# A change to a kernel

A Trainium2 kernel in raw Bass. Each change is traced through the code before it is run; then its result is given, and at the end why.

## The inputs

The reference program's inputs, by name, type and shape:

~~~text
L0_attn_x: float32 [16, 256, 128]
L0_attn_w_qkv: float32 [128, 384]
L0_attn_w_out: float32 [128, 128]
L0_attn_b_out: float32 [128]
L0_attn_proj: float32 [16, 8, 32]
L0_ffn_router_w: float32 [8, 128]
L0_ffn_router_b: float32 [8]
L0_ffn_temperature: float32 [1]
L0_ffn_wg: float32 [8, 128, 256]
L0_ffn_wp: float32 [8, 128, 256]
L0_ffn_wo: float32 [8, 256, 128]
~~~

## The kernel

This version passes the check below. Parts that the changes do not touch are left out, as marked.

~~~python
from contextlib import ExitStack
import concourse.bass as bass
from concourse import mybir
F32 = mybir.dt.float32
I32 = mybir.dt.int32
ALU = mybir.AluOpType
ACT = mybir.ActivationFunctionType
AX_X = mybir.AxisListType.X
P = 128
LN_EPS = 1e-5
DEN_EPS = 1e-6
GATE_EPS = 1e-8
SINKHORN_ITERS = 3
EXP_LN_TABLE = "natural_log_exp_and_others"
def build_program(nc, x, wqT, wkT, wv, w_out, b_out, proj, router_wT, router_b, temperature, w_expert, out):
    D = wv.shape[0]
    NT = x.shape[1] // D
    NB = NT // 2
    HEADS, F = 16, proj.shape[1]
    HD = D // HEADS
    E = router_wT.shape[1]
    FF = w_expert.shape[2] // 3
    FC = FF // P
    FEAT = HEADS * F
    CH = FEAT // P
    HC = HEADS // CH
    VC = HC * HD
    AUG = VC + HC
    TOPK = 2
    ST = 256
    SLOT_TILES = (NT * P * TOPK - E) // ST + E
    GROUP = 4
    NG = NT // GROUP
    RING = 8
    ROUTED = 2
    LINKS = 8
    EARLY = 8
    slots_x = nc.dram_tensor("slots_x", [SLOT_TILES * ST, D], F32, kind="Internal").ap()
    slots_y = nc.dram_tensor("slots_y", [SLOT_TILES * ST, D], F32, kind="Internal").ap()
    with ExitStack() as ctx:
        def sb(name, shape, dt=F32):
            return ctx.enter_context(nc.sbuf_tensor(name, shape, dt))
        def sem(name):
            return ctx.enter_context(nc.semaphore(name))
        ident = sb("ident", [P, P])
# ... lines 46 to 54 left out
        acc = sb("acc", [P, NT, D])
# ... lines 56 to 82 left out
        W = NT * E
# ... lines 84 to 94 left out
        weight = [sb(f"weight{k}", [P, NT]) for k in range(TOPK)]
# ... lines 96 to 101 left out
        past = sb("past", [P, SLOT_TILES, E])
        expert_f = sb("expert_f", [P, SLOT_TILES])
        expert_i = sb("expert_i", [P, SLOT_TILES], I32)
        w_up = [sb(f"w_up{i}", [P, 2 * FF]) for i in range(2)]
        w_down = [sb(f"w_down{i}", [P, FF]) for i in range(2)]
        x_tile = [sb(f"x_tile{i}", [P, 2, D]) for i in range(2)]
        xT_tile = [sb(f"xT_tile{i}", [P, ST]) for i in range(2)]
        gate_act = [sb(f"gate_act{i}", [P, FC * ST]) for i in range(2)]
        hidden = [sb(f"hidden{i}", [P, FC, ST]) for i in range(2)]
        y_tile = [sb(f"y_tile{i}", [P, 2, D]) for i in range(2)]
        y_back = sb("y_back", [P, RING, TOPK, D])
        bank = [ctx.enter_context(nc.psum_tensor(f"bank{i}", [P, 512], F32)) for i in range(8)]
        V_BANK, Z_BANK, QT_BANK, KV_BANK, ROUTE_BANK = 0, 1, 5, 6, 7
        ND = CH * AUG
# ... lines 116 to 130 left out
        attT_ready, attT_copied, proj_ready, acc_added = (
            sem(n) for n in ("attT_ready", "attT_copied", "proj_ready", "acc_added"))
# ... lines 133 to 137 left out
        gates_exped, mask_ready, counts_ready, slots_ready, experts_ready = (
            sem(n) for n in ("gates_exped", "mask_ready", "counts_ready", "slots_ready", "experts_ready"))
        scattered = sem("scattered")
        w_up_landed = [sem(f"w_up_landed{i}") for i in range(2)]
        w_down_landed = [sem(f"w_down_landed{i}") for i in range(2)]
        rows_landed = [sem(f"rows_landed{i}") for i in range(2)]
        y_stored = [sem(f"y_stored{i}") for i in range(2)]
        xT_ready, xT_copied, up_ready, relu_done, hidden_ready, y_ready, y_copied = (
            sem(n) for n in ("xT_ready", "xT_copied", "up_ready", "relu_done", "hidden_ready", "y_ready", "y_copied"))
        gathered = [sem(f"gathered{i}") for i in range(RING)]
        first_added, combined, out_stored = sem("first_added"), sem("combined"), sem("out_stored")
        N_WEIGHTS = 9
        def routing_tile(j):
            return (j % 2) * NB + j // 2
        def by_tile(t):
            return t[:, :].rearrange("p (i e) -> p i e", e=E)
        def wide(t, n):
            return t[:, :].unsqueeze(2).broadcast_to([P, t.shape[1], n])
        def over_tiles(t, n):
            return t[:, :].unsqueeze(1).broadcast_to([P, n, t.shape[1]])
        def late(v, n):
            return not isinstance(v, int) or v >= n
        def attend_early(engine, step):
            step(-1, -1, 1, back=False, tail=False, route=True)
            step(0, 0, 0, tail=False, route=True)
            for b in range(1, ROUTED):
                step(b, b // 2, b % 2, route=True)
            with engine.Fori(ROUTED // 2, EARLY // 2 - 1) as i:
                step(2 * i, i, 0)
                step(2 * i + 1, i, 1)
            step(EARLY - 2, EARLY // 2 - 1, 0)
            step(EARLY - 1, EARLY // 2 - 1, 1, front=False)
            step(EARLY, EARLY // 2, 0, front=False, back=False)
        def attend_late(step):
            for b in range(EARLY - 1, NB + 1):
                step(b, b // 2, b % 2, front=b + 1 < NB, back=EARLY <= b < NB, tail=b > EARLY)
        def experts(engine, step):
            step(0, 0, 0)
            step(1, 0, 1)
            with engine.Fori(1, SLOT_TILES // 2 - 2) as i:
                step(2 * i, i, 0)
                step(2 * i + 1, i, 1)
            for k in range(SLOT_TILES // 2 * 2 - 4, SLOT_TILES):
                step(k, k // 2, k % 2)
        block = ctx.enter_context(nc.Block())
        @block.sync
        def _(sp):
            for g in range(NG):
                cols = slice(g * GROUP * D, (g + 1) * GROUP * D)
                sp.dma_start(acc[:, g * GROUP:(g + 1) * GROUP, :].rearrange("p j d -> p (j d)"),
                             x[:, cols]).then_inc(x_landed[g], 16)
            sp.wait_ge(zeros_set, 1)
            ZR = ST * SLOT_TILES // P
            for r in range(0, ZR, 2):
                rows = slots_x.rearrange("(p r) d -> p (r d)", p=P)
                sp.dma_start(rows[:, r * D:(r + 2) * D], zeros[:, :]).then_inc(zeros_landed, 16)
            def stage(f_half, par):
                f = 2 * f_half + par
                sp.wait_ge(z_ready, 4 * (f - 1))
                sp.wait_ge(v_ready, f - 1)
                src = xnT[:, bass.ds(f * (2 * P), 2 * P)]
                sp.dma_start(xT_stage[par][:, :], src).then_inc(xT_staged[par], 16)
            sp.wait_ge(xnT_copied, NG)
            with sp.Fori(ROUTED // 2, EARLY // 2 - 1) as i:
                stage(i, 1)
                stage(i + 1, 0)
            expert_reg = sp.alloc_register("expert_reg")
            ys = slots_y.rearrange("(k t p) d -> k p t d", t=2, p=P)
            xs = slots_x.rearrange("(k t p) d -> k p t d", t=2, p=P)
            def load_rows(k, par):
                if late(k, 2):
                    sp.wait_ge(xT_ready, k - 1)
                sp.dma_start(x_tile[par][:, :, :],
                             xs[bass.ds(k, 1), :, :, :].rearrange("a p t d -> (a p) t d"))\
                    .then_inc(rows_landed[par], 16)
            def expert_of(k):
                sp.reg_load(expert_reg, expert_i[0:1, bass.ds(k, 1)])
                return bass.ds(sp.snap(expert_reg, min_val=0, max_val=E - 1), 1)
            def load_up(k, par):
                e = expert_of(k)
                if late(k, 2):
                    sp.wait_ge(up_ready, 2 * k - 2)
                sp.dma_start(w_up[par][:, :], w_expert[e, :, 0:2 * FF].rearrange("a p n -> (a p) n"))\
                    .then_inc(w_up_landed[par], 16)
            def load_down(k, par):
                e = expert_of(k)
                if late(k, 2):
                    sp.wait_ge(y_ready, k - 1)
                sp.dma_start(w_down[par][:, :], w_expert[e, :, 2 * FF:3 * FF].rearrange("a p n -> (a p) n"))\
                    .then_inc(w_down_landed[par], 16)
            def store_tile(k, par):
                sp.wait_ge(y_copied, k + 1)
                sp.dma_start(ys[bass.ds(k, 1), :, :, :].rearrange("a p t d -> (a p) t d"),
                             y_tile[par][:, :, :]).then_inc(y_stored[par], 16)
            def expert_step(k, k_half, par):
                if not isinstance(k, int) or k + 4 < SLOT_TILES:
                    load_rows(k + 4, par)
                if not isinstance(k, int) or k + 3 < SLOT_TILES:
                    load_up(k + 3, 1 - par)
                if not isinstance(k, int) or k + 2 < SLOT_TILES:
                    load_down(k + 2, par)
                store_tile(k, par)
            sp.wait_ge(experts_ready, 1)
            load_up(0, 0)
            load_up(1, 1)
            load_down(0, 0)
            load_down(1, 1)
            sp.wait_ge(scattered, 16 * NT * TOPK)
            for k in range(4):
                load_rows(k, k % 2)
            load_up(2, 0)
            experts(sp, expert_step)
            for g in range(NG):
                sp.wait_ge(combined, GROUP * (g + 1))
                cols = slice(g * GROUP * D, (g + 1) * GROUP * D)
                sp.dma_start(out[:, cols], acc[:, g * GROUP:(g + 1) * GROUP, :].rearrange("p j d -> p (j d)"))\
                    .then_inc(out_stored, 16)
            sp.wait_ge(out_stored, 16 * NG)
        @block.gpsimd
        def _(pool):
            pool.memset(zeros[:, :], 0.0).then_inc(zeros_set, 1)
            pool.memset(ident[:, :], 0.0).then_inc(zeros_set, 1)
            pool.memset(eps_tile[:, :], LN_EPS).then_inc(consts_set, 1)
            pool.memset(ones[:, :], 1.0).then_inc(consts_set, 1)
# ... lines 262 to 282 left out
            for g in range(NG):
# ... lines 284 to 287 left out
                pool.wait_ge(base_added, 2 * g + 1)
                pool.tensor_tensor(tiles, tiles, over_tiles(b_out_sb, GROUP), ALU.add).then_inc(base_added, 1)
            pool.wait_ge(slots_ready, TOPK)
            pool.wait_ge(zeros_landed, 16 * (ST * SLOT_TILES // P // 2))
            for j in range(NT):
                i = routing_tile(j)
                for k in range(TOPK):
                    pool.indirect_dma_start(slots_x, bass.IndirectOffsetOnAxis(slot_i[k][:, i:i + 1], 0),
                                            xn[:, j, :], None).then_inc(scattered, 16)
            pool.wait_ge(y_stored[0], 16 * ((SLOT_TILES + 1) // 2))
            pool.wait_ge(y_stored[1], 16 * (SLOT_TILES // 2))
            for j in range(NT):
                i = routing_tile(j)
                if j >= RING:
                    pool.wait_ge(combined, j - RING + 1)
                for k in range(TOPK):
                    pool.indirect_dma_start(y_back[:, j % RING, k, :], None, slots_y,
                                            bass.IndirectOffsetOnAxis(slot_i[k][:, i:i + 1], 0))\
                        .then_inc(gathered[j % RING], 16)
            for r in range(RING):
                pool.wait_ge(gathered[r], 16 * TOPK * (NT // RING))
        CONSTS = 8
        @block.tensor
        def _(pe):
            pe.wait_ge(weights_landed, 16 * N_WEIGHTS)
            pe.wait_ge(diag_ready, 1)
            diag = proj_diag[:, :, :].rearrange("p h f -> p (h f)")
            pe.matmul(bank[2][:, :], wkT_sb[:, :], diag, start=True, stop=True).then_inc(w_feat_ready, 1)
            pe.matmul(bank[3][:, :], wqT_sb[:, :], diag, start=True, stop=True).then_inc(w_feat_ready, 1)
            def transposes(g):
                if g >= 2:
# ... lines 319 to 341 left out
            def z(n, f, f_half, par):
                if n == 0 and not isinstance(f, int):
                    pe.wait_ge(xT_staged[par], 16 * (f_half + par - ROUTED // 2))
                if late(f, 1):
                    pe.wait_ge(z_shifted, 4 * f + n - 3)
                pe.matmul(bank[Z_BANK + n][:, :], xT(f, par, n % 2),
                          w_feat[:, n // 2, :], start=True, stop=True).then_inc(z_ready, 1)
            def v(f, par):
                if late(f, 1):
                    pe.wait_ge(v_copied, f)
                for h in range(2):
                    mm = pe.matmul(bank[V_BANK][:, h * P:(h + 1) * P], xT(f, par, h),
                                   wv_sb[:, :], start=True, stop=True)
                mm.then_inc(v_ready, 1)
            def kv(b, par):
                pe.wait_ge(feat_ready, 4 * b + 2)
                pe.wait_ge(v_copied, b + 1)
                if late(b, 1):
                    pe.wait_ge(att_ready, b)
                if isinstance(b, int) and b == EARLY:
                    pe.wait_ge(y_copied, SLOT_TILES)
                for c in range(CH):
                    for h in range(2):
                        mm = pe.matmul(bank[KV_BANK][:, c * AUG:(c + 1) * AUG], feat[par][h][:, c * P:(c + 1) * P],
                                       v_aug[par][:, h, c, :], start=(h == 0), stop=(h == 1))
                mm.then_inc(kv_ready, 1)
# ... lines 368 to 377 left out
            def numden(b, par):
                pe.wait_ge(qT_copied, 2 * b + 2)
                pe.wait_ge(kv_masked, b + 1)
                for h in range(2):
                    for c in range(CH):
                        at = ND + (h * CH + c) * AUG
                        mm = pe.matmul(bank[KV_BANK][:, at:at + AUG], qT_sb[h][:, c * P:(c + 1) * P],
                                       kv_sb[par][:, c, :], start=True, stop=True)
                mm.then_inc(nd_ready, 1)
            def attention_T(b):
                pe.wait_ge(att_ready, b + 1)
                for h in range(2):
                    mm = pe.transpose(bank[V_BANK][:, (2 + h) * P:(3 + h) * P], att[:, h * P:(h + 1) * P],
                                      ident[:, :])
                mm.then_inc(attT_ready, 1)
# ... lines 393 to 400 left out
            def route_link(n):
                part = n % 5
                if n >= 5 * SINKHORN_ITERS:
                    if n == 5 * SINKHORN_ITERS + 1:
                        pe.wait_ge(mask_ready, 1)
                        pe.matmul(bank[ROUTE_BANK][:, 0:W], earlier[:, :], mask[:, :], start=True, stop=True)
                        pe.matmul(bank[ROUTE_BANK][:, W:2 * W], ones[:, :], mask[:, :], start=True, stop=True)\
                            .then_inc(counts_ready, 1)
                elif part == 2:
                    pe.wait_ge(row_normed, n // 5 + 1)
                    for h in range(2):
                        mm = pe.transpose(bank[ROUTE_BANK][:, h * P:(h + 1) * P], row_log[:, h * P:(h + 1) * P],
                                          ident[:, :])
                    mm.then_inc(cols_in, 1)
                elif part == 4:
                    pe.wait_ge(col_normed, n // 5 + 1)
                    for h in range(2):
                        mm = pe.transpose(bank[ROUTE_BANK][:, W + h * P:W + (h + 1) * P],
                                          col_log[:, h * P:(h + 1) * P], ident[:, :])
                    mm.then_inc(rows_in, 1)
            def step(b, b_half, par, front=True, back=True, tail=True, route=False):
                f, f_half, f_par = b + 1, b_half + par, 1 - par
                link = LINKS * f if route else None
                if front:
                    z(0, f, f_half, f_par)
                if route and link >= 1:
                    route_link(link - 1)
                if front:
                    z(1, f, f_half, f_par)
                if route:
                    for n in range(3):
                        route_link(link + n)
                    z(2, f, f_half, f_par)
                if back:
                    kv(b, par)
                if front:
                    v(f, f_par)
                if tail:
                    attention_T(b - 1)
                if back:
                    qT(0, b, par)
                if route:
                    route_link(link + 3)
                    route_link(link + 4)
                    z(3, f, f_half, f_par)
                elif front:
                    z(2, f, f_half, f_par)
                if back:
                    qT(1, b, par)
                if route:
                    route_link(link + 5)
                    route_link(link + 6)
                elif front:
                    z(3, f, f_half, f_par)
                if tail:
                    project(b - 1, last=not back)
                if back:
                    numden(b, par)
            pe.wait_ge(w_feat_copied, 2)
            attend_early(pe, step)
            def rows_T(k, k_half, par):
                pe.wait_ge(rows_landed[par], 16 * (k_half + 1))
                if late(k, 2):
                    pe.wait_ge(xT_copied, k - 1)
                for t in range(2):
                    mm = pe.transpose(bank[par][:, t * P:(t + 1) * P], x_tile[par][:, t, :], ident[:, :])
                mm.then_inc(xT_ready, 1)
            def up(k, k_half, par):
                pe.wait_ge(xT_copied, k + 1)
                pe.wait_ge(w_up_landed[par], 16 * (k_half + 1))
                if late(k, 2):
                    pe.wait_ge(hidden_ready, k - 1)
                for half in range(2):
                    for c in range(FC):
                        at = half * FF + c * P
                        mm = pe.matmul(bank[2 + 2 * half + par][:, c * ST:(c + 1) * ST], w_up[par][:, at:at + P],
                                       xT_tile[par][:, :], start=True, stop=True)
                    mm.then_inc(up_ready, 1)
            def down(k, k_half, par):
                pe.wait_ge(w_down_landed[par], 16 * (k_half + 1))
                pe.wait_ge(hidden_ready, k + 1)
                if late(k, 2):
                    pe.wait_ge(y_copied, k - 1)
                for t in range(2):
                    for c in range(FC):
                        mm = pe.matmul(bank[6 + par][:, t * D:(t + 1) * D], hidden[par][:, c, t * P:(t + 1) * P],
                                       w_down[par][:, c * D:(c + 1) * D], start=(c == 0), stop=(c == FC - 1))
                mm.then_inc(y_ready, 1)
            def expert_step(k, k_half, par):
                if not isinstance(k, int) or k + 2 < SLOT_TILES:
                    rows_T(k + 2, k_half + 1, par)
                if not isinstance(k, int) or k + 1 < SLOT_TILES:
                    up(k + 1, k_half + par, 1 - par)
                down(k, k_half, par)
            pe.wait_ge(acc_added, EARLY)
            rows_T(0, 0, 0)
            rows_T(1, 0, 1)
# ... lines 498 to 501 left out
        def _(act):
# ... lines 503 to 526 left out
            def features(n, f, par):
                act.wait_ge(z_shifted, 4 * f + n + 1)
                if late(f, 2):
                    if n < 2:
                        act.wait_ge(kv_ready, f - 1)
                    else:
                        act.wait_ge(qT_ready, 2 * f - 4 + n - 1)
                act.activation(feat[par][n][:, :], z_sb[n][:, :], ACT.Exp).then_inc(feat_ready, 1)
# ... lines 535 to 550 left out
            def route_link(n):
                it, part = n // 5, n % 5
                if n == 5 * SINKHORN_ITERS:
                    act.wait_ge(rows_in, SINKHORN_ITERS)
                    act.activation(gate_exp[:, :], bank[ROUTE_BANK][:, W:2 * W], ACT.Exp).then_inc(gates_exped, 1)
                elif n < 5 * SINKHORN_ITERS:
                    if part == 0:
                        act.wait_ge(row_shifted, it + 1)
                        act.activation(row_exp[:, :], row_shift[:, :], ACT.Exp).then_inc(row_exped, 1)
                    elif part == 1:
                        act.wait_ge(row_summed, it + 1)
                        act.activation(row_ln[:, :], row_sum[:, :], ACT.Ln).then_inc(row_lned, 1)
                    elif part == 3:
                        act.wait_ge(col_maxed, it + 1)
                        act.activation(col_exp[:, :], bank[ROUTE_BANK][:, 0:W], ACT.Exp, bias=col_negmax[:, :],
                                       accum_out=col_sum[:, :]).then_inc(col_summed, 1)
                        act.wait_ge(col_summed, it + 1)
                        act.activation(col_ln[:, :], col_sum[:, :], ACT.Ln).then_inc(col_lned, 1)
            def step(b, b_half, par, front=True, back=True, tail=True, route=False):
                f, f_par = b + 1, 1 - par
                link = LINKS * f if route else None
                def links(*slots):
                    for n in slots:
                        if route:
                            route_link(link + n)
                links(0)
                if front:
                    features(0, f, f_par)
                links(1, 2)
                if front:
                    features(1, f, f_par)
                links(3, 4)
                if tail:
                    copy_attT(b - 1)
                if front:
                    copy_v(f, f_par)
                if back:
                    copy_qT(0, b)
                if route:
                    features(2, f, f_par)
                    links(5, 6)
                if back:
                    copy_qT(1, b)
                if front and not route:
                    features(2, f, f_par)
                if front:
                    features(3, f, f_par)
                links(7)
            attend_early(act, step)
            def copy_xT(k, par):
                act.wait_ge(xT_ready, k + 1)
                if late(k, 2):
                    act.wait_ge(up_ready, 2 * k - 2)
                act.copy(xT_tile[par][:, :], bank[par][:, 0:ST]).then_inc(xT_copied, 1)
            def relu(k, par):
                act.wait_ge(up_ready, 2 * k + 1)
                if late(k, 2):
                    act.wait_ge(hidden_ready, k - 1)
                act.activation(gate_act[par][:, :], bank[2 + par][:, :], ACT.Relu).then_inc(relu_done, 1)
            def expert_step(k, k_half, par):
                if not isinstance(k, int) or k + 2 < SLOT_TILES:
                    copy_xT(k + 2, par)
                if not isinstance(k, int) or k + 1 < SLOT_TILES:
                    relu(k + 1, 1 - par)
            copy_xT(0, 0)
            copy_xT(1, 1)
            relu(0, 0)
            experts(act, expert_step)
            attend_late(step)
        @block.vector
        def _(dve):
            dve.memset(chunk_mask[:, :], 0.0).then_inc(chunk_mask_set, 1)
            dve.wait_ge(chunk_mask_set, 1)
            for m in range(HC):
                rows = slice(F * m, F * (m + 1))
                dve.memset(chunk_mask[rows, HD * m:HD * (m + 1)], 1.0).then_inc(chunk_mask_set, 1)
                dve.memset(chunk_mask[rows, VC + m:VC + m + 1], 1.0).then_inc(chunk_mask_set, 1)
            def statistics(g):
                dve.wait_ge(x_landed[g], 16)
# ... lines 630 to 656 left out
            def z(n, f, link=None):
                args = bank[Z_BANK + n][:, :].rearrange("p (h f) -> p h f", f=F)
                dve.wait_ge(z_ready, 4 * f + n + 1)
                dve.tensor_reduce(neg_max[n][:, :], args, AX_X, ALU.max, negate=True).then_inc(z_negmax, 1)
                if link is not None:
                    route_link(link + 2 * n)
                dve.wait_ge(z_negmax, 4 * f + n + 1)
                if late(f, 1):
                    dve.wait_ge(feat_ready, 4 * f + n - 3)
                dve.tensor_tensor(z_sb[n][:, :].rearrange("p (h f) -> p h f", f=F), args, wide(neg_max[n], F), ALU.add)\
                    .then_inc(z_shifted, 1)
                if link is not None:
                    route_link(link + 2 * n + 1)
            def mask_kv(b, par):
                dve.wait_ge(kv_ready, b + 1)
                if late(b, 2):
                    dve.wait_ge(nd_ready, b - 1)
                dve.tensor_tensor(kv_sb[par][:, :, :], bank[KV_BANK][:, 0:CH * AUG].rearrange("p (c a) -> p c a", c=CH),
                                  over_tiles(chunk_mask, CH), ALU.mult).then_inc(kv_masked, 1)
            def divide(b):
                nd = bank[KV_BANK][:, ND:ND + 2 * CH * AUG].rearrange("p (c a) -> p c a", a=AUG)
                dve.wait_ge(nd_ready, b + 1)
                dve.tensor_scalar(den[:, :, :], nd[:, :, VC:AUG], DEN_EPS, None, ALU.add).then_inc(den_step, 1)
                dve.wait_ge(den_step, 2 * b + 1)
                dve.reciprocal(inv_den[:, :, :], den[:, :, :]).then_inc(den_step, 1)
# ... lines 682 to 688 left out
            def add_projection(b):
                dve.wait_ge(proj_ready, b + 1)
                tiles = acc[:, bass.ds(2 * b, 2), :]
                dve.tensor_tensor(tiles, bank[QT_BANK][:, 0:2 * P].rearrange("p (t d) -> p t d", t=2), tiles, ALU.add)\
                    .then_inc(acc_added, 1)
            own = [0]
            def settle(ins):
                own[0] += 1
                ins.then_inc(route_step, 1)
                dve.wait_ge(route_step, own[0])
# ... lines 699 to 704 left out
            def route_link(n):
                it, part = n // 5, n % 5
                if n < 5 * SINKHORN_ITERS:
                    if part == 0:
                        if it == 0:
                            src = scores[:, :]
                        else:
                            dve.wait_ge(rows_in, it)
                            src = bank[ROUTE_BANK][:, W:2 * W]
                        src = src.rearrange("p (i e) -> p i e", e=E)
                        settle(dve.tensor_reduce(row_max[:, :], src, AX_X, ALU.max))
                        dve.tensor_tensor(by_tile(row_shift), src, wide(row_max, E), ALU.subtract)\
                            .then_inc(row_shifted, 1)
                    elif part == 1:
                        dve.wait_ge(row_exped, it + 1)
                        dve.tensor_reduce(row_sum[:, :], by_tile(row_exp), AX_X, ALU.add).then_inc(row_summed, 1)
                    elif part == 2:
                        dve.wait_ge(row_lned, it + 1)
                        dve.tensor_tensor(by_tile(row_log), by_tile(row_shift), wide(row_ln, E), ALU.subtract)\
                            .then_inc(row_normed, 1)
                    elif part == 3:
                        dve.wait_ge(cols_in, it + 1)
                        dve.tensor_reduce(col_negmax[:, :], bank[ROUTE_BANK][:, 0:W], AX_X, ALU.max, negate=True)\
                            .then_inc(col_maxed, 1)
                    elif part == 4:
                        dve.wait_ge(col_lned, it + 1)
                        dve.tensor_scalar(col_log[:, :], bank[ROUTE_BANK][:, 0:W], col_negmax[:, :], col_ln[:, :],
                                          ALU.add, ALU.subtract).then_inc(col_normed, 1)
                elif n == 5 * SINKHORN_ITERS:
                    dve.wait_ge(gates_exped, 1)
                    settle(dve.tensor_reduce(gate_sum[:, :], by_tile(gate_exp), AX_X, ALU.add))
                    settle(dve.tensor_scalar(gate_sum[:, :], gate_sum[:, :], GATE_EPS, None, ALU.add))
                    settle(dve.reciprocal(gate_inv[:, :], gate_sum[:, :]))
                    settle(dve.tensor_tensor(by_tile(gates), by_tile(gate_exp), wide(gate_inv, E), ALU.mult))
                    choose(0, gates)
                elif n == 5 * SINKHORN_ITERS + 1:
                    settle(dve.scalar_tensor_tensor(rest[:, :], chosen[0][:, :], -4.0, gates[:, :], ALU.mult, ALU.add))
                    choose(1, rest)
                    dve.tensor_tensor(mask[:, :], chosen[0][:, :], chosen[1][:, :], ALU.add).then_inc(mask_ready, 1)
                elif n == 5 * SINKHORN_ITERS + 2:
                    place()
                elif n == 5 * SINKHORN_ITERS + 3:
                    settle(dve.tensor_tensor(top_sum[:, :], top[0][:, :], top[1][:, :], ALU.add))
                    settle(dve.tensor_scalar(top_sum[:, :], top_sum[:, :], GATE_EPS, None, ALU.add))
                    settle(dve.reciprocal(top_inv[:, :], top_sum[:, :]))
                    for k in range(TOPK):
                        settle(dve.tensor_tensor(weight[k][:, :], top[k][:, :], top_inv[:, :], ALU.mult))
            def place():
# ... lines 753 to 773 left out
                settle(dve.tensor_tensor(past[:, :, :], tile_number[:, :, :], over_tiles(tiles_end, SLOT_TILES), ALU.is_ge))
                settle(dve.tensor_reduce(expert_f[:, :], past[:, :, :], AX_X, ALU.add))
                dve.tensor_scalar(expert_i[:, :], expert_f[:, :], float(E - 1), None, ALU.min).then_inc(experts_ready, 1)
            def step(b, b_half, par, front=True, back=True, tail=True, route=False):
                f = b + 1
                link = LINKS * f if route else None
                if tail:
                    divide(b - 1)
                if front:
                    z(0, f, link)
                    z(1, f, link)
                if back:
                    mask_kv(b, par)
                if front:
                    z(2, f, link)
                    z(3, f, link)
                if tail:
                    add_projection(b - 1)
            dve.wait_ge(chunk_mask_set, 1 + 2 * HC)
            dve.wait_ge(consts_set, CONSTS)
            settle(dve.tensor_scalar(temp_lim[:, :], temp_sb[:, :], 0.1, None, ALU.max))
            settle(dve.reciprocal(inv_temp[:, :], temp_lim[:, :]))
            dve.wait_ge(scores_ready, NG)
            settle(dve.tensor_tensor(by_tile(scores), bank[ROUTE_BANK][:, 0:W].rearrange("p (i e) -> p i e", e=E),
                                     over_tiles(router_b_sb, NT), ALU.add))
            settle(dve.tensor_scalar(scores[:, :], scores[:, :], inv_temp[:, :], None, ALU.mult))
            dve.wait_ge(base_added, 2 * NG)
            attend_early(dve, step)
            def multiply(k, par):
                dve.wait_ge(relu_done, k + 1)
                dve.wait_ge(up_ready, 2 * k + 2)
                if late(k, 2):
                    dve.wait_ge(y_ready, k - 1)
                dve.tensor_tensor(hidden[par][:, :, :].rearrange("p c s -> p (c s)"), bank[4 + par][:, :],
                                  gate_act[par][:, :], ALU.mult).then_inc(hidden_ready, 1)
            def copy_y(k, k_half, par):
                dve.wait_ge(y_ready, k + 1)
                if late(k, 2):
                    dve.wait_ge(y_stored[par], 16 * k_half)
                dve.tensor_copy(y_tile[par][:, :, :].rearrange("p t d -> p (t d)"), bank[6 + par][:, 0:2 * D])\
                    .then_inc(y_copied, 1)
            def expert_step(k, k_half, par):
                if not isinstance(k, int) or k + 1 < SLOT_TILES:
                    multiply(k + 1, 1 - par)
                copy_y(k, k_half, par)
            multiply(0, 0)
            experts(dve, expert_step)
            def add_row(j, k, done):
                i = routing_tile(j)
                dve.scalar_tensor_tensor(acc[:, j, :], y_back[:, j % RING, k, :], weight[k][:, i:i + 1],
                                         acc[:, j, :], ALU.mult, ALU.add).then_inc(done, 1)
            def combine(g):
                tiles = range(g * GROUP, (g + 1) * GROUP)
                dve.wait_ge(acc_added, (g + 1) * GROUP // 2)
                for j in tiles:
                    dve.wait_ge(gathered[j % RING], 16 * TOPK * (j // RING + 1))
                    add_row(j, 0, first_added)
                for j in tiles:
                    dve.wait_ge(first_added, j + 1)
                    add_row(j, 1, combined)
            def late_step(b, b_half, par, front, back, tail):
                step(b, b_half, par, front=front, back=back, tail=tail)
                if EARLY <= b < EARLY + LATE_GROUPS:
                    combine(b - EARLY)
            LATE_GROUPS = min(NG, NB + 1 - EARLY, EARLY - 1)
            attend_late(late_step)
            for g in range(LATE_GROUPS, NG):
                combine(g)
def kernel(L0_attn_x, L0_attn_w_qkv, L0_attn_w_out, L0_attn_b_out, L0_attn_proj, L0_ffn_router_w, L0_ffn_router_b,
           L0_ffn_temperature, L0_ffn_wg, L0_ffn_wp, L0_ffn_wo):
    import numpy as np
    import concourse.bacc as bacc
    from concourse.bass_utils import run_bass_kernel_spmd
    x = np.asarray(L0_attn_x)
    B, T, D = x.shape
    NT = B * T // P
    w_qkv = np.asarray(L0_attn_w_qkv)
    wg, wp, wo = (np.asarray(a) for a in (L0_ffn_wg, L0_ffn_wp, L0_ffn_wo))
    E, _, FF = wg.shape
    wo_rows = wo.reshape(E, FF // P, P, D).transpose(0, 2, 1, 3).reshape(E, P, FF // P * D)
    arrays = {
        "x_dram": x.reshape(NT, P, D).transpose(1, 0, 2).reshape(P, NT * D),
        "wqT_dram": w_qkv[:, 0:D].T,
        "wkT_dram": w_qkv[:, D:2 * D].T,
        "wv_dram": w_qkv[:, 2 * D:3 * D],
        "w_out_dram": np.asarray(L0_attn_w_out),
        "b_out_dram": np.asarray(L0_attn_b_out).reshape(1, D),
        "proj_dram": np.asarray(L0_attn_proj).reshape(D, -1),
        "router_wT_dram": np.asarray(L0_ffn_router_w).T,
        "router_b_dram": np.asarray(L0_ffn_router_b).reshape(1, E),
        "temperature_dram": np.asarray(L0_ffn_temperature).reshape(1, 1),
        "w_expert_dram": np.concatenate([wg, wp, wo_rows], axis=2),
    }
    arrays = {n: np.ascontiguousarray(a) for n, a in arrays.items()}
    nc = bacc.Bacc("TRN2", target_bir_lowering=False, num_devices=1)
    args = [nc.dram_tensor(n, a.shape, mybir.dt.from_np(a.dtype), kind="ExternalInput").ap() for n, a in arrays.items()]
    out = nc.dram_tensor("out_dram", (P, NT * D), F32, kind="ExternalOutput").ap()
    build_program(nc, *args, out)
    r = run_bass_kernel_spmd(nc, [arrays], core_ids=[0])
    got = np.asarray(r.results[0]["out_dram"])
    return got.reshape(P, NT, D).transpose(1, 0, 2).reshape(B, T, D)
~~~

## The check

Each version is built for the chip and then run in the instruction-level simulator with its race detector on. The run must end, and the outputs must be finite and agree with the reference within bounds. A version can fail by a data race, a semaphore race, a deadlock, NaN or inf, wrong values, a read of memory that it has not written, or a refusal by the build. The simulator fills memory that was never written with NaN and refuses most reads of bytes that still belong to an earlier tile. The race detector takes semaphore waits and drains, with what follows from them, as order. Queue order serves between TensorE's matmuls and transposes, except in the row-tile case below; on another engine it does not order a compute instruction's write after an earlier compute instruction's read, whatever the distance. It also counts as data races, when nothing orders them, two engines on one PSUM bank and 32-partition quadrant, reads included; two matmuls from different row tiles of one tiling mode into one bank and quadrant; and two Pool instructions in which different Q7 cores both read or both write the same 16 partitions, the cores being counted from each operand's start partition. A wait on an engine's compute instruction covers its earlier compute instructions. Most reads of SBUF or PSUM bytes last written under another tensor's name are refused, padding included.

## Change 1, to the kernel above

~~~diff
--- before.py
+++ after.py
@@ -35,6 +35,7 @@
     ROUTED = 2
     LINKS = 8
     EARLY = 8
+    LATE_GROUPS = min(NG, NB + 1 - EARLY, EARLY - 1)
     slots_x = nc.dram_tensor("slots_x", [SLOT_TILES * ST, D], F32, kind="Internal").ap()
     slots_y = nc.dram_tensor("slots_y", [SLOT_TILES * ST, D], F32, kind="Internal").ap()
     with ExitStack() as ctx:
@@ -102,8 +103,7 @@
         past = sb("past", [P, SLOT_TILES, E])
         expert_f = sb("expert_f", [P, SLOT_TILES])
         expert_i = sb("expert_i", [P, SLOT_TILES], I32)
-        w_up = [sb(f"w_up{i}", [P, 2 * FF]) for i in range(2)]
-        w_down = [sb(f"w_down{i}", [P, FF]) for i in range(2)]
+        w_tile = [sb(f"w_tile{i}", [P, 3 * FF]) for i in range(4)]
         x_tile = [sb(f"x_tile{i}", [P, 2, D]) for i in range(2)]
         xT_tile = [sb(f"xT_tile{i}", [P, ST]) for i in range(2)]
         gate_act = [sb(f"gate_act{i}", [P, FC * ST]) for i in range(2)]
@@ -138,14 +138,14 @@
         gates_exped, mask_ready, counts_ready, slots_ready, experts_ready = (
             sem(n) for n in ("gates_exped", "mask_ready", "counts_ready", "slots_ready", "experts_ready"))
         scattered = sem("scattered")
-        w_up_landed = [sem(f"w_up_landed{i}") for i in range(2)]
-        w_down_landed = [sem(f"w_down_landed{i}") for i in range(2)]
+        w_landed = [sem(f"w_landed{i}") for i in range(4)]
         rows_landed = [sem(f"rows_landed{i}") for i in range(2)]
         y_stored = [sem(f"y_stored{i}") for i in range(2)]
         xT_ready, xT_copied, up_ready, relu_done, hidden_ready, y_ready, y_copied = (
             sem(n) for n in ("xT_ready", "xT_copied", "up_ready", "relu_done", "hidden_ready", "y_ready", "y_copied"))
         gathered = [sem(f"gathered{i}") for i in range(RING)]
-        first_added, combined, out_stored = sem("first_added"), sem("combined"), sem("out_stored")
+        row_added = [sem(f"row{k}_added") for k in range(TOPK)]
+        out_stored = sem("out_stored")
         N_WEIGHTS = 9
         def routing_tile(j):
             return (j % 2) * NB + j // 2
@@ -171,14 +171,19 @@
         def attend_late(step):
             for b in range(EARLY - 1, NB + 1):
                 step(b, b // 2, b % 2, front=b + 1 < NB, back=EARLY <= b < NB, tail=b > EARLY)
+        def ahead(n, q, r):
+            return 4 * q + r + n, q + (r + n) // 4, (r + n) % 4
+        def exists(k):
+            return not isinstance(k, int) or k < SLOT_TILES
         def experts(engine, step):
-            step(0, 0, 0)
-            step(1, 0, 1)
-            with engine.Fori(1, SLOT_TILES // 2 - 2) as i:
-                step(2 * i, i, 0)
-                step(2 * i + 1, i, 1)
-            for k in range(SLOT_TILES // 2 * 2 - 4, SLOT_TILES):
-                step(k, k // 2, k % 2)
+            for k in range(4):
+                step(k // 4, k % 4)
+            last = (SLOT_TILES - 4) // 4
+            with engine.Fori(1, last) as q:
+                for r in range(4):
+                    step(q, r)
+            for k in range(4 * last, SLOT_TILES):
+                step(k // 4, k % 4)
         block = ctx.enter_context(nc.Block())
         @block.sync
         def _(sp):
@@ -204,51 +209,39 @@
             expert_reg = sp.alloc_register("expert_reg")
             ys = slots_y.rearrange("(k t p) d -> k p t d", t=2, p=P)
             xs = slots_x.rearrange("(k t p) d -> k p t d", t=2, p=P)
-            def load_rows(k, par):
+            def load_rows(k, q, r):
                 if late(k, 2):
                     sp.wait_ge(xT_ready, k - 1)
-                sp.dma_start(x_tile[par][:, :, :],
+                sp.dma_start(x_tile[r % 2][:, :, :],
                              xs[bass.ds(k, 1), :, :, :].rearrange("a p t d -> (a p) t d"))\
-                    .then_inc(rows_landed[par], 16)
-            def expert_of(k):
+                    .then_inc(rows_landed[r % 2], 16)
+            def load_weights(k, q, r):
                 sp.reg_load(expert_reg, expert_i[0:1, bass.ds(k, 1)])
-                return bass.ds(sp.snap(expert_reg, min_val=0, max_val=E - 1), 1)
-            def load_up(k, par):
-                e = expert_of(k)
-                if late(k, 2):
-                    sp.wait_ge(up_ready, 2 * k - 2)
-                sp.dma_start(w_up[par][:, :], w_expert[e, :, 0:2 * FF].rearrange("a p n -> (a p) n"))\
-                    .then_inc(w_up_landed[par], 16)
-            def load_down(k, par):
-                e = expert_of(k)
-                if late(k, 2):
-                    sp.wait_ge(y_ready, k - 1)
-                sp.dma_start(w_down[par][:, :], w_expert[e, :, 2 * FF:3 * FF].rearrange("a p n -> (a p) n"))\
-                    .then_inc(w_down_landed[par], 16)
-            def store_tile(k, par):
+                e = bass.ds(sp.snap(expert_reg, min_val=0, max_val=E - 1), 1)
+                if late(k, 4):
+                    sp.wait_ge(y_ready, k - 3)
+                sp.dma_start(w_tile[r][:, :], w_expert[e, :, :].rearrange("a p n -> (a p) n"))\
+                    .then_inc(w_landed[r], 16)
+            def store_tile(k, q, r):
                 sp.wait_ge(y_copied, k + 1)
                 sp.dma_start(ys[bass.ds(k, 1), :, :, :].rearrange("a p t d -> (a p) t d"),
-                             y_tile[par][:, :, :]).then_inc(y_stored[par], 16)
-            def expert_step(k, k_half, par):
-                if not isinstance(k, int) or k + 4 < SLOT_TILES:
-                    load_rows(k + 4, par)
-                if not isinstance(k, int) or k + 3 < SLOT_TILES:
-                    load_up(k + 3, 1 - par)
-                if not isinstance(k, int) or k + 2 < SLOT_TILES:
-                    load_down(k + 2, par)
-                store_tile(k, par)
+                             y_tile[r % 2][:, :, :]).then_inc(y_stored[r % 2], 16)
+            def expert_step(q, r):
+                weights, rows = ahead(3, q, r), ahead(4, q, r)
+                if exists(weights[0]) and late(weights[0], 4):
+                    load_weights(*weights)
+                if exists(rows[0]):
+                    load_rows(*rows)
+                store_tile(*ahead(0, q, r))
             sp.wait_ge(experts_ready, 1)
-            load_up(0, 0)
-            load_up(1, 1)
-            load_down(0, 0)
-            load_down(1, 1)
+            for k in range(4):
+                load_weights(*ahead(k, 0, 0))
             sp.wait_ge(scattered, 16 * NT * TOPK)
             for k in range(4):
-                load_rows(k, k % 2)
-            load_up(2, 0)
+                load_rows(*ahead(k, 0, 0))
             experts(sp, expert_step)
             for g in range(NG):
-                sp.wait_ge(combined, GROUP * (g + 1))
+                sp.wait_ge(row_added[1], GROUP * (g + 1))
                 cols = slice(g * GROUP * D, (g + 1) * GROUP * D)
                 sp.dma_start(out[:, cols], acc[:, g * GROUP:(g + 1) * GROUP, :].rearrange("p j d -> p (j d)"))\
                     .then_inc(out_stored, 16)
@@ -299,7 +292,7 @@
             for j in range(NT):
                 i = routing_tile(j)
                 if j >= RING:
-                    pool.wait_ge(combined, j - RING + 1)
+                    pool.wait_ge(row_added[1], j - RING + 1)
                 for k in range(TOPK):
                     pool.indirect_dma_start(y_back[:, j % RING, k, :], None, slots_y,
                                             bass.IndirectOffsetOnAxis(slot_i[k][:, i:i + 1], 0))\
@@ -431,10 +424,10 @@
                     for n in range(3):
                         route_link(link + n)
                     z(2, f, f_half, f_par)
+                if front:
+                    v(f, f_par)
                 if back:
                     kv(b, par)
-                if front:
-                    v(f, f_par)
                 if tail:
                     attention_T(b - 1)
                 if back:
@@ -458,40 +451,40 @@
                     numden(b, par)
             pe.wait_ge(w_feat_copied, 2)
             attend_early(pe, step)
-            def rows_T(k, k_half, par):
-                pe.wait_ge(rows_landed[par], 16 * (k_half + 1))
+            def rows_T(k, q, r):
+                pe.wait_ge(rows_landed[r % 2], 16 * (2 * q + r // 2 + 1))
                 if late(k, 2):
                     pe.wait_ge(xT_copied, k - 1)
                 for t in range(2):
-                    mm = pe.transpose(bank[par][:, t * P:(t + 1) * P], x_tile[par][:, t, :], ident[:, :])
+                    mm = pe.transpose(bank[r % 2][:, t * P:(t + 1) * P], x_tile[r % 2][:, t, :], ident[:, :])
                 mm.then_inc(xT_ready, 1)
-            def up(k, k_half, par):
+            def up(k, q, r):
                 pe.wait_ge(xT_copied, k + 1)
-                pe.wait_ge(w_up_landed[par], 16 * (k_half + 1))
+                pe.wait_ge(w_landed[r], 16 * (q + 1))
                 if late(k, 2):
                     pe.wait_ge(hidden_ready, k - 1)
                 for half in range(2):
                     for c in range(FC):
                         at = half * FF + c * P
-                        mm = pe.matmul(bank[2 + 2 * half + par][:, c * ST:(c + 1) * ST], w_up[par][:, at:at + P],
-                                       xT_tile[par][:, :], start=True, stop=True)
+                        mm = pe.matmul(bank[2 + 2 * half + r % 2][:, c * ST:(c + 1) * ST], w_tile[r][:, at:at + P],
+                                       xT_tile[r % 2][:, :], start=True, stop=True)
                     mm.then_inc(up_ready, 1)
-            def down(k, k_half, par):
-                pe.wait_ge(w_down_landed[par], 16 * (k_half + 1))
+            def down(k, q, r):
                 pe.wait_ge(hidden_ready, k + 1)
                 if late(k, 2):
                     pe.wait_ge(y_copied, k - 1)
                 for t in range(2):
                     for c in range(FC):
-                        mm = pe.matmul(bank[6 + par][:, t * D:(t + 1) * D], hidden[par][:, c, t * P:(t + 1) * P],
-                                       w_down[par][:, c * D:(c + 1) * D], start=(c == 0), stop=(c == FC - 1))
+                        at = 2 * FF + c * D
+                        mm = pe.matmul(bank[6 + r % 2][:, t * D:(t + 1) * D], hidden[r % 2][:, c, t * P:(t + 1) * P],
+                                       w_tile[r][:, at:at + D], start=(c == 0), stop=(c == FC - 1))
                 mm.then_inc(y_ready, 1)
-            def expert_step(k, k_half, par):
-                if not isinstance(k, int) or k + 2 < SLOT_TILES:
-                    rows_T(k + 2, k_half + 1, par)
-                if not isinstance(k, int) or k + 1 < SLOT_TILES:
-                    up(k + 1, k_half + par, 1 - par)
-                down(k, k_half, par)
+            def expert_step(q, r):
+                if exists(ahead(2, q, r)[0]):
+                    rows_T(*ahead(2, q, r))
+                if exists(ahead(1, q, r)[0]):
+                    up(*ahead(1, q, r))
+                down(*ahead(0, q, r))
             pe.wait_ge(acc_added, EARLY)
             rows_T(0, 0, 0)
             rows_T(1, 0, 1)
@@ -597,24 +590,24 @@
                     features(3, f, f_par)
                 links(7)
             attend_early(act, step)
-            def copy_xT(k, par):
+            def copy_xT(k, q, r):
                 act.wait_ge(xT_ready, k + 1)
                 if late(k, 2):
                     act.wait_ge(up_ready, 2 * k - 2)
-                act.copy(xT_tile[par][:, :], bank[par][:, 0:ST]).then_inc(xT_copied, 1)
-            def relu(k, par):
+                act.copy(xT_tile[r % 2][:, :], bank[r % 2][:, 0:ST]).then_inc(xT_copied, 1)
+            def relu(k, q, r):
                 act.wait_ge(up_ready, 2 * k + 1)
                 if late(k, 2):
                     act.wait_ge(hidden_ready, k - 1)
-                act.activation(gate_act[par][:, :], bank[2 + par][:, :], ACT.Relu).then_inc(relu_done, 1)
-            def expert_step(k, k_half, par):
-                if not isinstance(k, int) or k + 2 < SLOT_TILES:
-                    copy_xT(k + 2, par)
-                if not isinstance(k, int) or k + 1 < SLOT_TILES:
-                    relu(k + 1, 1 - par)
-            copy_xT(0, 0)
-            copy_xT(1, 1)
-            relu(0, 0)
+                act.activation(gate_act[r % 2][:, :], bank[2 + r % 2][:, :], ACT.Relu).then_inc(relu_done, 1)
+            def expert_step(q, r):
+                if exists(ahead(2, q, r)[0]):
+                    copy_xT(*ahead(2, q, r))
+                if exists(ahead(1, q, r)[0]):
+                    relu(*ahead(1, q, r))
+            copy_xT(0, 0, 0)
+            copy_xT(1, 0, 1)
+            relu(0, 0, 0)
             experts(act, expert_step)
             attend_late(step)
         @block.vector
@@ -691,6 +684,17 @@
                 tiles = acc[:, bass.ds(2 * b, 2), :]
                 dve.tensor_tensor(tiles, bank[QT_BANK][:, 0:2 * P].rearrange("p (t d) -> p t d", t=2), tiles, ALU.add)\
                     .then_inc(acc_added, 1)
+            def combine(g, k):
+                if k == 0:
+                    dve.wait_ge(acc_added, (g + 1) * GROUP // 2)
+                for j in range(g * GROUP, (g + 1) * GROUP):
+                    if k == 0:
+                        dve.wait_ge(gathered[j % RING], 16 * TOPK * (j // RING + 1))
+                    else:
+                        dve.wait_ge(row_added[0], j + 1)
+                    i = routing_tile(j)
+                    dve.scalar_tensor_tensor(acc[:, j, :], y_back[:, j % RING, k, :], weight[k][:, i:i + 1],
+                                             acc[:, j, :], ALU.mult, ALU.add).then_inc(row_added[k], 1)
             own = [0]
             def settle(ins):
                 own[0] += 1
@@ -774,7 +778,7 @@
                 settle(dve.tensor_tensor(past[:, :, :], tile_number[:, :, :], over_tiles(tiles_end, SLOT_TILES), ALU.is_ge))
                 settle(dve.tensor_reduce(expert_f[:, :], past[:, :, :], AX_X, ALU.add))
                 dve.tensor_scalar(expert_i[:, :], expert_f[:, :], float(E - 1), None, ALU.min).then_inc(experts_ready, 1)
-            def step(b, b_half, par, front=True, back=True, tail=True, route=False):
+            def step(b, b_half, par, front=True, back=True, tail=True, route=False, group=None):
                 f = b + 1
                 link = LINKS * f if route else None
                 if tail:
@@ -784,8 +788,13 @@
                     z(1, f, link)
                 if back:
                     mask_kv(b, par)
+                if group is not None:
+                    combine(group, 0)
                 if front:
                     z(2, f, link)
+                if group is not None:
+                    combine(group, 1)
+                if front:
                     z(3, f, link)
                 if tail:
                     add_projection(b - 1)
@@ -799,46 +808,32 @@
             settle(dve.tensor_scalar(scores[:, :], scores[:, :], inv_temp[:, :], None, ALU.mult))
             dve.wait_ge(base_added, 2 * NG)
             attend_early(dve, step)
-            def multiply(k, par):
+            def multiply(k, q, r):
                 dve.wait_ge(relu_done, k + 1)
                 dve.wait_ge(up_ready, 2 * k + 2)
                 if late(k, 2):
                     dve.wait_ge(y_ready, k - 1)
-                dve.tensor_tensor(hidden[par][:, :, :].rearrange("p c s -> p (c s)"), bank[4 + par][:, :],
-                                  gate_act[par][:, :], ALU.mult).then_inc(hidden_ready, 1)
-            def copy_y(k, k_half, par):
+                dve.tensor_tensor(hidden[r % 2][:, :, :].rearrange("p c s -> p (c s)"), bank[4 + r % 2][:, :],
+                                  gate_act[r % 2][:, :], ALU.mult).then_inc(hidden_ready, 1)
+            def copy_y(k, q, r):
                 dve.wait_ge(y_ready, k + 1)
                 if late(k, 2):
-                    dve.wait_ge(y_stored[par], 16 * k_half)
-                dve.tensor_copy(y_tile[par][:, :, :].rearrange("p t d -> p (t d)"), bank[6 + par][:, 0:2 * D])\
+                    dve.wait_ge(y_stored[r % 2], 16 * (2 * q + r // 2))
+                dve.tensor_copy(y_tile[r % 2][:, :, :].rearrange("p t d -> p (t d)"), bank[6 + r % 2][:, 0:2 * D])\
                     .then_inc(y_copied, 1)
-            def expert_step(k, k_half, par):
-                if not isinstance(k, int) or k + 1 < SLOT_TILES:
-                    multiply(k + 1, 1 - par)
-                copy_y(k, k_half, par)
-            multiply(0, 0)
+            def expert_step(q, r):
+                if exists(ahead(1, q, r)[0]):
+                    multiply(*ahead(1, q, r))
+                copy_y(*ahead(0, q, r))
+            multiply(0, 0, 0)
             experts(dve, expert_step)
-            def add_row(j, k, done):
-                i = routing_tile(j)
-                dve.scalar_tensor_tensor(acc[:, j, :], y_back[:, j % RING, k, :], weight[k][:, i:i + 1],
-                                         acc[:, j, :], ALU.mult, ALU.add).then_inc(done, 1)
-            def combine(g):
-                tiles = range(g * GROUP, (g + 1) * GROUP)
-                dve.wait_ge(acc_added, (g + 1) * GROUP // 2)
-                for j in tiles:
-                    dve.wait_ge(gathered[j % RING], 16 * TOPK * (j // RING + 1))
-                    add_row(j, 0, first_added)
-                for j in tiles:
-                    dve.wait_ge(first_added, j + 1)
-                    add_row(j, 1, combined)
             def late_step(b, b_half, par, front, back, tail):
-                step(b, b_half, par, front=front, back=back, tail=tail)
-                if EARLY <= b < EARLY + LATE_GROUPS:
-                    combine(b - EARLY)
-            LATE_GROUPS = min(NG, NB + 1 - EARLY, EARLY - 1)
+                group = b - EARLY if EARLY <= b < EARLY + LATE_GROUPS else None
+                step(b, b_half, par, front=front, back=back, tail=tail, group=group)
             attend_late(late_step)
             for g in range(LATE_GROUPS, NG):
-                combine(g)
+                combine(g, 0)
+                combine(g, 1)
 def kernel(L0_attn_x, L0_attn_w_qkv, L0_attn_w_out, L0_attn_b_out, L0_attn_proj, L0_ffn_router_w, L0_ffn_router_b,
            L0_ffn_temperature, L0_ffn_wg, L0_ffn_wp, L0_ffn_wo):
     import numpy as np
~~~

### Trace

1. Hunks in order.
 - `LATE_GROUPS` moves to the top with the same formula.
 - `w_up`/`w_down` (two each) become `w_tile`, four of `[P, 3 * FF]`.
 - `w_landed[4]` replaces the four landing semaphores; `row_added[k]` replaces `first_added` and `combined`.
 - `ahead`, `exists` and a four-way `experts` loop are new.
 - SP: `load_rows`, `load_weights`, `store_tile`, `expert_step` and the prologue are reindexed.
 - SP's output stores and Pool's gathers wait on `row_added[1]`.
 - PE `step`: `v(f)` moves before `kv(b)` (bank 0 against bank 6).
 - PE, ACT and DVE expert functions take `(k, q, r)`.
 - DVE: `combine(g, k)` is split by k and moves inside `step`, around `z(2, f)`, through `group`.

2. Sizes. `row_log` is transposed as two P-wide halves and read back over W, so W = NT * E = 256. A consistent reading is NT = 32, E = 8: NB = 16, NG = 8, SLOT_TILES = (8192 - 8)//256 + 8 = 39. FC * ST = 512 fits a bank with FC = 2, FF = 256. Weight storage goes from 6 KiB to 12 KiB per partition; the total cannot be formed because many allocations are left out.

3. Loop coverage. `last = (SLOT_TILES - 4) // 4` = 8. The prologue runs tiles 0 to 3, the loop q = 1..7 runs 4 to 31, the tail 32 to 38. The furthest look-ahead in the loop is 31 + 4 = 35, within 39. `ahead(4, q, 3)` gives k = 4q+7, q+1, r = 3, which is consistent. Every tile is visited once.

4. Does a weight load overwrite a tile still read? `sp.wait_ge(y_ready, k - 3)` for k = 4 asks for 1, meaning `down(0)` finished, and `up(0)` lies before it on PE. For k = 38 it asks for 35, so `down(34)`, the same slot r = 2. `up` waits `16 * (q + 1)` on `w_landed[r]`: k = 4 gives 32, the second load of slot 0. Only one load per semaphore is in flight, since the next needs `down` of the present one. `down` lost its landing wait, but `up(k)` on the same queue already waited. In the prologue, tiles 0 to 3 load once and `late(weights[0], 4)` skips tile 3 in step 0. Closed.

5. Can the expert engines wait in a circle? In SP step k, `load_weights(k+3)` needs `y_ready` k and `load_rows(k+4)` needs `xT_ready` k+3, which `rows_T(k+2)` of PE step k gives. That PE step needs rows k+2, loaded at SP step k-2, and weights k+1, also loaded then. The store needs `y_copied` k+1 after `down(k)`. Nothing later on SP is needed first.

6. Other expert counts. `rows_landed` asks `16 * (2 * q + r // 2 + 1)`; for k = 7 that is 16 * 4, the fourth odd tile. `y_stored` asks `16 * (2 * q + r // 2)`; for k = 6 it is 48, the stores of tiles 0, 2, 4. `up` slices `w_tile[r]` below 2FF, `down` from `2 * FF + c * D`; with D = 128 the last end is 768. These agree. The lines that follow `rows_T(1, 0, 1)` are left out.

7. `v(f)` before `kv(b)`: does bank 0 or `v_aug` lose an order? `v(f)` waits `v_copied` >= f, so `copy_v(b)` finished; on ACT it follows `copy_attT(b-2)`, and the wait covers that earlier read of bank 0. `attention_T(b-1)` still follows `v(f)`, and ACT copies attT before v in `step`. `copy_v(f)` writes the `v_aug` of parity f, last read by `kv(b-1)`, which is still earlier on PE than `v(f)`. `kv(b)` already waited `v_copied` b+1, so no new dependency appears. The body of `copy_v` is left out; the printed order suffices for bank 0.

8. Expert to late transition. Late step b = 7 runs `v(8)` into bank 0; `up(38)` waited `xT_copied` 39, so ACT's last read of bank 0 is over. `kv(8)` keeps `y_copied` >= SLOT_TILES for bank 6. Closed.

9. `combine` inside `step`. For b = 8 to 8 + LATE_GROUPS - 1, `late_step` passes `group = b - EARLY`. LATE_GROUPS = min(8, 9, 7) = 7, so groups 0..6 at b = 8..14. In `step` the order is `divide(b-1)`, `z(0)`, `z(1)`, `mask_kv`, `combine(group, 0)`, `z(2)`, `combine(group, 1)`, `z(3)`, `add_projection(b-1)`. Question: does `dve.wait_ge(acc_added, (g + 1) * GROUP // 2)` see enough increments, when the producer now comes after it on the same queue?

10. Counting `acc_added`. Only `add_projection` increments it, once per call. Early steps 1 to 8 have a tail and add blocks 0..7, total 8 (PE waits for exactly `EARLY`). Late steps 7 and 8 have no tail (`tail=b > EARLY`). Step 9 adds block 8, so before its own last line late step b has seen b - 1 increments for b >= 9, and 8 at b = 8.
 - b = 8, g = 0: needs 2, has 8.
 - b = 11, g = 3: needs 8, has 10.
 - b = 13, g = 5: needs 12, has 12.
 - b = 14, g = 6: needs 14, has 13.
 The fourteenth increment is `add_projection(13)`, the last line of this same step 14, behind the wait on DVE. Nothing else raises the semaphore. In the earlier code `combine(b - EARLY)` ran after `step`, where 14 had been issued; the cap `EARLY - 1` was exact for that placement and is one too large here.

11. Does the size reading matter? With NT = 64 the cap is still EARLY - 1 = 7, so g = 6 arises again. Only NT near 16 would shrink LATE_GROUPS to 1, but then the late phase would have no front or back work at all, contrary to a schedule that splits blocks at EARLY with NB beyond it. The stall stands.

12. The rest of the combine path. At b = 8, `gathered[j % RING]` for j = 0..3 needs only Pool's first gathers, which wait for all y stores. Gather j = 8 needs `row_added[1]` >= 1, given by `combine(0, 1)`. `row_added[0]` >= j + 1 orders the second add of a tile after its first. `z(2)` in between touches other buffers. No earlier fault shows.

13. Weighing. The weight ring, the four-way loop and the PE reorder close on their waits. The wait for 14 on `acc_added` in late step 14 stands ahead of its only remaining producer on the same DVE queue, on every schedule. DVE would stop there, and PE, ACT, SP and Pool would then starve behind it. The forecast is a deadlock.

Verdict before the run: it deadlocks (chance of passing: 3 in 100).

### Result

The version deadlocked.

~~~text
DeadlockException: Deadlock detected!
simulate(): machine quiescent with 40 timeline(s) still parked — deadlock:
  core 0 I-2029: parked on SemWait { wait: SyncWait { sync_type: semaphore, id: 140, ant_name: Some("att_ready"), wait_mode: sem_ge_imm, wait_value: Some(15), wait_reg: None }, receive_overhead_ns: 29 }
  core 0 I-2645: parked on SemWait { wait: SyncWait { sync_type: semaphore, id: 130, ant_name: Some("z_shifted"), wait_mode: sem_ge_imm, wait_value: Some(63), wait_reg: None }, receive_overhead_ns: 4 }
  core 0 I-3666: parked on SemWait { wait: SyncWait { sync_type: semaphore, id: 144, ant_name: Some("acc_added"), wait_mode: sem_ge_imm, wait_value: Some(14), wait_reg: None }, receive_overhead_ns: 11 }
[cut]
~~~

## Trying a fix

Step 10 found this fault. `acc_added` 14 is DVE's wait in `combine(6, 0)` of late step 14. `z_shifted` 63 is ACT's `features(2, 15)`, behind it; `att_ready` 15 is PE's `kv(15)`, which step 15's `divide(14)` would likely serve. The rest is cut.

~~~diff
--- before.py
+++ after.py
@@ -36,5 +36,5 @@
     LINKS = 8
     EARLY = 8
-    LATE_GROUPS = min(NG, NB + 1 - EARLY, EARLY - 1)
+    LATE_GROUPS = min(NG, NB + 1 - EARLY, EARLY - 2)
     slots_x = nc.dram_tensor("slots_x", [SLOT_TILES * ST, D], F32, kind="Internal").ap()
     slots_y = nc.dram_tensor("slots_y", [SLOT_TILES * ST, D], F32, kind="Internal").ap()
~~~

Before its last line, late step b has b - 1 increments, and its group asks for 2 * (b - EARLY + 1). With EARLY = 8 these meet at b = 13, 12 against 12, so six groups fit. Group 6 falls to the final loop, after all projections, and keeps its `gathered` and `row_added` order. No storage changes. The remaining risk is a race that the deadlock hid in the late overlap or the weight ring; the printed waits show none. Chance of passing: 91 in 100.

The patched version passed the check.

The run confirms that the stall is gone and that no hidden race shows; the patched version was not run on a chip. Capping the groups at six cures the fault, but takes group 6's adds out of late step 14. Starting each group one late step later, in `late_step`, would be another place. The forecast's "late step b has b - 1 increments" is false at b = 8, which has 8.

## Why change 1 failed

The deciding rule is in-order waiting: an engine parked on a semaphore cannot reach an increment queued behind the wait. It rests on the strict FIFO that the Trainium skill's "PSUM — Partial Sum Buffer" page gives VectorE. Before the change, `combine` ran after `step`, so that step's `add_projection` was already queued. A chip would likely hang too (not run).

The trace in hindsight. Step 10 decided it.

Step 13 is false in "PE, ACT, SP and Pool would then starve": at the trace's NT = 32, groups 0 to 5 raise `row_added[1]` to 24, and Pool's largest wait is 31 - 8 + 1 = 24, so Pool can finish its gathers.

Step 11 names only NT = 64 and NT near 16. NT = 24 would give `min(6, 5, 7)` = 5 groups and no stall, but the two P-wide halves of `row_log` and the 2W columns of one bank fix W = NT * E at 256, which 24 does not divide, so the step's conclusion holds. Step 2's sizes were a reading; the message confirms that block 15 and group 6 exist, but does not fix NT. Steps 6 and 7 noted left-out lines without resting the finding on them.

To carry over. When a consumer is moved ahead of its producer on the same engine's queue, recount each semaphore wait at its new position, and recheck any trip cap that was exact for the old position.
